# Pre-norm transformer block with causal attention and ReLU feed-forward

A Trainium2 kernel in raw Bass for eight cores, and a series of changes to it. Each change is traced through the code, then its result is given.

Each of eight cores handles one batch element of 2048 × 1024: the Vector engine normalizes rows, TensorE transposes them through `identb` into `arena`, and ScalarE evicts them into `lnf_sb`. Attention runs 320 steps over 8 head pairs, each step being `score` into two of banks 0 to 3, `Exp` into one of three `p_sb` slots, and `pv` with the ones columns of `v_all` producing the row sums. The next pair's `qk` matmuls are woven between the steps according to `FILL`, and the Vector engine evicts them into the double-buffered `qpair` and `kpair`. The output, scaled by the summed `wout`, is added to `x_sb`, and the feed-forward part then runs in four groups of 512 tokens through `h1_sb`. `wstage` holds `wout`, `wv`, `wqk` and `w1` in turn, and counted semaphores order the reuse of it and of the other buffers that engines share.

## The reference

~~~python
import numpy as np
import jax
import jax.numpy as jnp
def _softmax(x, axis=-1):
    return jax.nn.softmax(x, axis=axis)
def _gelu(x):
    return jax.nn.gelu(x, approximate=True)
def _silu(x):
    return jax.nn.silu(x)
def _sigmoid(x):
    return jax.nn.sigmoid(x)
def _layernorm(x, axis=-1, eps=1e-5):
    m = jnp.mean(x, axis=axis, keepdims=True)
    v = jnp.var(x, axis=axis, keepdims=True)
    return (x - m) / jnp.sqrt(v + eps)
def _scatter_add(tgt, idx, src, axis=0):
    return tgt.at[idx].add(src)
def _segment_sum(src, seg, n):
    return jax.ops.segment_sum(src, seg, n)
kernel_name = 'mk_seq_preln_d1_jaxref_1024_676e24'
def setup_inputs(seed: int = 0):
    np.random.seed(seed)
    _w = jnp.asarray
    def _L0_attn_setup():
        import jax, jax.numpy as jnp
        import numpy as np
        key = jax.random.key(seed)
        k1, k2, k3 = jax.random.split(key, 3)
        B, S, D, N = (2, 2048, 1024, 16)
        H = D // N
        x = jax.random.normal(k1, (B, S, D), dtype=jnp.float32)
        W_qkv = jax.random.normal(k2, (N, D, 3 * H), dtype=jnp.float32) / np.sqrt(D).astype(np.float32)
        W_out = jax.random.normal(k3, (N, H, D), dtype=jnp.float32) / np.sqrt(D).astype(np.float32)
        return {'x': x, 'W_qkv': W_qkv, 'W_out': W_out}
    _L0_attn_in = _L0_attn_setup()
    def _L0_ffn_setup():
        import jax, jax.numpy as jnp
        import numpy as np
        B, S, D = (4, 2048, 1024)
        N_EXPERTS, EXPERT_SIZE = (16, 256)
        WIDTH = N_EXPERTS * EXPERT_SIZE
        key = jax.random.key(seed)
        k_x, k_w1, k_w2, k_g = jax.random.split(key, 4)
        x = jax.random.normal(k_x, (B, S, D), dtype=jnp.float32)
        w1 = jax.random.normal(k_w1, (D, WIDTH), dtype=jnp.float32) / np.sqrt(D).astype(np.float32)
        b1 = jnp.zeros((WIDTH,), dtype=jnp.float32)
        w2 = jax.random.normal(k_w2, (WIDTH, D), dtype=jnp.float32) / np.sqrt(WIDTH).astype(np.float32)
        b2 = jnp.zeros((D,), dtype=jnp.float32)
        return {'x': x, 'w1': w1, 'b1': b1, 'w2': w2, 'b2': b2}
    _L0_ffn_in = _L0_ffn_setup()
    _d = {
        "L0_attn_x": _L0_attn_in["x"],
        "L0_attn_W_qkv": _L0_attn_in["W_qkv"],
        "L0_attn_W_out": _L0_attn_in["W_out"],
        "L0_ffn_w1": _L0_ffn_in["w1"],
        "L0_ffn_b1": _L0_ffn_in["b1"],
        "L0_ffn_w2": _L0_ffn_in["w2"],
        "L0_ffn_b2": _L0_ffn_in["b2"],
    }
    _x0 = _d["L0_attn_x"]
    _d["L0_attn_x"] = jax.random.normal(jax.random.fold_in(jax.random.key(seed), 1), (8, 2048, 1024), dtype=_x0.dtype)
    del _x0
    return _d
def reference(L0_attn_x, L0_attn_W_qkv, L0_attn_W_out, L0_ffn_w1, L0_ffn_b1, L0_ffn_w2, L0_ffn_b2):
    def _L0_attn_ref(x, W_qkv, W_out):
        import jax, jax.numpy as jnp
        import numpy as np
        B, S, D = x.shape
        head_dim = W_qkv.shape[-1] // 3
        qkv = jnp.einsum('bsd,ndh->bnsh', x, W_qkv)
        q, k, v = jnp.split(qkv, 3, axis=-1)
        scale = jnp.asarray(1.0 / np.sqrt(head_dim), dtype=x.dtype)
        attn = jnp.einsum('bnqh,bnkh->bnqk', q, k) * scale
        mask = jnp.asarray(-10000000000.0, dtype=x.dtype) * (1.0 - jnp.tril(jnp.ones((S, S), dtype=x.dtype)))
        attn = jax.nn.softmax(attn + mask, axis=-1)
        out = jnp.einsum('bnqk,bnkh->bnqh', attn, v)
        out = out.reshape(B, -1, S)
        return jnp.einsum('bds,nhd->bsd', out, W_out)
    def _L0_ffn_ref(x, w1, b1, w2, b2):
        import jax, jax.numpy as jnp
        import numpy as np
        B, S, D = (4, 2048, 1024)
        N_EXPERTS, EXPERT_SIZE = (16, 256)
        WIDTH = N_EXPERTS * EXPERT_SIZE
        h = jax.nn.relu(jnp.einsum('bsd,dw->bsw', x, w1) + b1)
        return jnp.einsum('bsw,wd->bsd', h, w2) + b2
    x = L0_attn_x
    x = x + _L0_attn_ref(_layernorm(x, axis=-1), L0_attn_W_qkv, L0_attn_W_out)
    x = x + _L0_ffn_ref(_layernorm(x, axis=-1), L0_ffn_w1, L0_ffn_b1, L0_ffn_w2, L0_ffn_b2)
    return x
~~~

## The kernel

This version passes the check below.

~~~python
import numpy as np
from contextlib import ExitStack
import concourse.bass as bass
import concourse.mybir as mybir
from concourse.bass_utils import run_bass_kernel_spmd
F32 = mybir.dt.float32
BF16 = mybir.dt.bfloat16
AF = mybir.ActivationFunctionType
ALU = mybir.AluOpType
AP = bass.AP
S = 2048
D = 1024
NH = 16
HD = 64
NPAIR = NH // 2
TC = 16
DC = 8
W1N = 4096
NWW = 32
TF = 512
NG = S // TF
EPS = 1e-5
NEG = -1e10
STEPS = [(qb, j) for qb in range(4) for j in range(4 * qb + 4)]
NST = len(STEPS)
NSTEP = NPAIR * NST
FILL = [8 if j == 0 else 0 if j == 4 * qb + 3 else 1 for qb, j in STEPS]
def step_cols(n):
    pair, si = divmod(n, NST)
    qb, j = STEPS[si]
    qlo = max(128 * j, 512 * qb)
    return pair, qb, j, qlo, 512 * (qb + 1) - qlo, qlo - 512 * qb
def is_last(n):
    qb, j = STEPS[n % NST]
    return j == 4 * qb + 3
def build_program():
    nc = bass.Bass("TRN2", target_bir_lowering=False)
    x_d = nc.dram_tensor("x", [S, D], F32, kind="ExternalInput")
    wqk_d = nc.dram_tensor("wqk", [NPAIR, 128, DC * 256], F32, kind="ExternalInput")
    wv_d = nc.dram_tensor("wv", [128, DC * D], F32, kind="ExternalInput")
    wout_d = nc.dram_tensor("wout", [NH, HD, D], F32, kind="ExternalInput")
    w1_d = nc.dram_tensor("w1", [D, W1N], F32, kind="ExternalInput")
    b1_d = nc.dram_tensor("b1", [128, NWW], F32, kind="ExternalInput")
    w2_d = nc.dram_tensor("w2", [W1N, D], F32, kind="ExternalInput")
    b2_d = nc.dram_tensor("b2", [1, D], F32, kind="ExternalInput")
    identf_d = nc.dram_tensor("identf", [128, 128], F32, kind="ExternalInput")
    maskd_d = nc.dram_tensor("maskd", [128, 128], F32, kind="ExternalInput")
    y_d = nc.dram_tensor("y", [S, D], F32, kind="ExternalOutput")
    w1b_d = nc.dram_tensor("w1b", [8, 128, DC * 512], BF16, kind="Internal")
    w2b_d = nc.dram_tensor("w2b", [128, NWW * D], BF16, kind="Internal")
    with ExitStack() as ctx:
        def sb(name, shape, dt):
            return ctx.enter_context(nc.sbuf_tensor(name, shape, dt))
        def sem(name):
            return ctx.enter_context(nc.semaphore(name))
        x_sb = sb("x_sb", [128, TC, D], F32)
        lnf_sb = sb("lnf_sb", [128, DC, S], BF16)
        wstage = sb("wstage", [128, 8, 1024], BF16)
        identb = sb("identb_sb", [128, 128], BF16)
        maskd = sb("maskd_sb", [128, 128], BF16)
        b1c_sb = sb("b1c_sb", [128, NWW], F32)
        ones_sb = sb("ones_sb", [128, 128], BF16)
        WB_sb = sb("WB_sb", [128, D], F32)
        WBp_sb = sb("WBp_sb", [128, NPAIR, HD], F32)
        with nc.sbuf_tensor("lntm_sb", [128, 4, D], BF16) as lntm_sb:
            pass
        osc_sb = sb("osc_sb", [128, 2, 1024], F32)
        bst_sb = sb("bst_sb", [128, 2, 12], F32)
        bag_sb = sb("bag_sb", [128, 16, 2], F32)
        rsd_sb = sb("rsd_sb", [128, 16, 2], F32)
        cst_sb = sb("cst_sb", [128, 1], F32)
        actx = ExitStack()
        def asb(name, shape, dt):
            return actx.enter_context(nc.sbuf_tensor(name, shape, dt))
        v_all = asb("v_all", [128, TC, NPAIR, 192], BF16)
        qpair = asb("qpair", [128, 2, S], BF16)
        kpair = asb("kpair", [128, 2, S], BF16)
        p_sb = asb("p_sb", [128, 3, 1024], BF16)
        rec_sb = asb("rec_sb", [128, 512], F32)
        t_sb = asb("t_sb", [128, TC, 128], BF16)
        actx.close()
        w2hi_sb = sb("w2hi_sb", [128, 16, D], BF16)
        h1_sb = sb("h1_sb", [128, NWW, TF], BF16)
        lnf2_sb = sb("lnf2_sb", [128, 2, DC, TF], BF16)
        arena = ctx.enter_context(nc.psum_tensor([128, 8, 512], F32))
        AR = 8 * 512
        def bankap(b, n=512, row0=0, rows=128):
            return AP(arena, row0 * AR + b * 512, [[AR, rows], [1, n]])
        def w2ap(ww, col):
            if ww < 16:
                return AP(lnf_sb, ww * D + col, [[16 * D, 128], [1, 512]])
            return AP(w2hi_sb, (ww - 16) * D + col, [[16 * D, 128], [1, 512]])
        def slotap(s, dims):
            return AP(wstage, s * 1024, [[8 * 1024, 128]] + dims)
        x_in = [sem(f"x_in{i}") for i in range(4)]
        cst_in, mask_in, b1_in = sem("cst_in"), sem("mask_in"), sem("b1_in")
        wout_in = [sem(f"wout_in{i}") for i in range(4)]
        wv_in = [sem(f"wv_in{i}") for i in range(8)]
        wqk_in = [sem(f"wqk_in{i}") for i in range(4)]
        w1_cast, w2_cast = sem("w1_cast"), sem("w2_cast")
        w1b_in = [sem(f"w1b_in{i}") for i in range(2)]
        w2b_in = [sem(f"w2b_in{i}") for i in range(4)]
        b2_in, y_out = sem("b2_in"), sem("y_out")
        pe_wb, pe_tp, pe_v, pe_qk = sem("pe_wb"), sem("pe_tp"), sem("pe_v"), sem("pe_qk")
        pe_s, pe_pv = sem("pe_s"), sem("pe_pv")
        pe_f1, pe_f2 = sem("pe_f1"), sem("pe_f2")
        act_sd, act_lnf, act_v = sem("act_sd"), sem("act_lnf"), sem("act_v")
        act_p, act_rec = sem("act_p"), sem("act_rec")
        dve_init, dve_wb, dve_st = sem("dve_init"), sem("dve_wb"), sem("dve_st")
        dve_rstd, dve_ln, dve_qk = sem("dve_rstd"), sem("dve_ln"), sem("dve_qk")
        dve_oc, dve_t = sem("dve_oc"), sem("dve_t")
        dve_h1, dve_y = sem("dve_h1"), sem("dve_y")
        pool_b2, pool_ones = sem("pool_b2"), sem("pool_ones")
        def sync(e):
            for q in range(4):
                if q > 0:
                    e.wait_ge(x_in[q - 1], 16)
                e.dma_start(
                    AP(x_sb, q * 4 * D, [[TC * D, 128], [D, 4], [1, D]]),
                    AP(x_d, q * 4 * 128 * D, [[D, 128], [128 * D, 4], [1, D]]),
                ).then_inc(x_in[q], 16)
            e.dma_start(b1c_sb[:, :], b1_d.ap()).then_inc(b1_in, 16)
            def w1_load(n):
                e.dma_start(
                    slotap(4 * (n % 2), [[1, DC * 512]]),
                    AP(w1b_d, (n % 8) * 128 * DC * 512, [[DC * 512, 128], [1, DC * 512]]),
                ).then_inc(w1b_in[n % 2], 16)
            e.wait_ge(w1_cast, 16 * 8)
            for n in range(2):
                e.wait_ge(pe_qk, 48 + 16 * n)
                w1_load(n)
            e.wait_ge(w2_cast, 16 * 8)
            for i in range(4):
                if i == 2:
                    e.wait_ge(pe_pv, NSTEP)
                buf = lnf_sb if i < 2 else w2hi_sb
                e.dma_start(
                    AP(buf, (i % 2) * 8 * D, [[16 * D, 128], [1, 8 * D]]),
                    AP(w2b_d, i * 8 * D, [[NWW * D, 128], [1, 8 * D]]),
                ).then_inc(w2b_in[i], 16)
            for g in range(NG):
                for n in range(8 * g + 2, min(8 * g + 10, 8 * NG)):
                    e.wait_ge(pe_f1, 4 * (n - 2) + 4)
                    w1_load(n)
                for i in range(8 * g, 8 * g + 8):
                    e.wait_ge(dve_y, i + 1)
                    e.dma_start(
                        AP(y_d, (i // 2) * 128 * D + 512 * (i % 2), [[D, 128], [1, 512]]),
                        x_sb[:, i // 2, 512 * (i % 2):512 * (i % 2) + 512],
                    ).then_inc(y_out, 16)
            e.wait_ge(b1_in, 16)
            for i in range(4):
                e.wait_ge(x_in[i], 16)
                e.wait_ge(w2b_in[i], 16)
            for i in range(2):
                e.wait_ge(w1b_in[i], 16 * 16)
            e.wait_ge(y_out, 16 * 8 * NG)
        def gpsimd(e):
            e.dma_start(identb[:, :], identf_d.ap()).then_inc(cst_in, 16)
            e.dma_start(maskd[:, :], maskd_d.ap()).then_inc(mask_in, 16)
            for k in range(4):
                if k == 0:
                    e.wait_ge(x_in[0], 16)
                e.dma_start(
                    slotap(2 * k, [[1024, 2], [1, 1024]]),
                    AP(wout_d, k * 256 * D, [[D, 128], [128 * D, 2], [1, D]]),
                ).then_inc(wout_in[k], 16)
            for dc in range(DC):
                e.wait_ge(pe_wb, dc // 2 + 1)
                e.dma_start(
                    slotap(dc, [[1, D]]), AP(wv_d, dc * D, [[DC * D, 128], [1, D]])
                ).then_inc(wv_in[dc], 16)
            e.memset(
                AP(v_all, 64, [[TC * NPAIR * 192, 128], [192, TC * NPAIR], [1, 64]]), 1.0
            ).then_inc(pool_ones)
            e.wait_ge(dve_wb, 1)
            e.dma_start(WB_sb[:, :], AP(b2_d, 0, [[0, 128], [1, D]])).then_inc(b2_in, 16)
            for n in range(NPAIR):
                if n == 0:
                    e.wait_ge(pe_v, TC)
                if n >= 4:
                    e.wait_ge(pe_qk, 8 * (n - 4) + 8)
                e.dma_start(
                    slotap(2 * (n % 4), [[1, DC * 256]]),
                    AP(wqk_d, n * 128 * DC * 256, [[DC * 256, 128], [1, DC * 256]]),
                ).then_inc(wqk_in[n % 4], 16)
                if n >= 4:
                    for k in range(2 * n - 8, 2 * n - 6):
                        e.dma_start(
                            AP(w1b_d, k * 128 * DC * 512, [[DC * 512, 128], [512, DC], [1, 512]]),
                            AP(w1_d, 512 * k, [[W1N, 128], [128 * W1N, DC], [1, 512]]),
                        ).then_inc(w1_cast, 16)
                        e.dma_start(
                            AP(w2b_d, 4 * k * D, [[NWW * D, 128], [D, 4], [1, D]]),
                            AP(w2_d, 4 * k * 128 * D, [[D, 128], [128 * D, 4], [1, D]]),
                        ).then_inc(w2_cast, 16)
            e.wait_ge(b2_in, 16)
            for c in range(TC):
                e.wait_ge(dve_ln, TC + c + 1)
                e.tensor_add(x_sb[:, c, :], x_sb[:, c, :], WB_sb[:, :]).then_inc(pool_b2)
            e.wait_ge(cst_in, 16)
            e.wait_ge(mask_in, 16)
            e.wait_ge(w1_cast, 16 * 8)
            e.wait_ge(w2_cast, 16 * 8)
            for i in range(4):
                e.wait_ge(wout_in[i], 16)
            for i in range(8):
                e.wait_ge(wv_in[i], 16)
            for i in range(4):
                e.wait_ge(wqk_in[i], 32)
        def tensor(e):
            def transposes(buf, bank):
                for dc in range(DC):
                    mm = e.matmul(
                        AP(arena, bank * 512 + dc * 128, [[AR, 128], [1, 128]]),
                        lntm_sb[:, buf, dc * 128:(dc + 1) * 128], identb[:, :],
                        start=True, stop=True, skip_group_check=True)
                mm.then_inc(pe_tp)
            def v_chunk(c):
                e.wait_ge(act_lnf, c + 1)
                if c == 1:
                    e.wait_ge(dve_wb, 1)
                if c >= 2:
                    e.wait_ge(act_v, c - 1)
                for h in range(2):
                    for dc in range(DC):
                        if c == 0 and h == 0:
                            e.wait_ge(wv_in[dc], 16)
                        mm = e.matmul(
                            bankap(4 + 2 * (c % 2) + h),
                            lnf_sb[:, dc, c * 128:(c + 1) * 128],
                            wstage[:, dc, h * 512:(h + 1) * 512],
                            start=(dc == 0), stop=(dc == DC - 1),
                            skip_group_check=True)
                mm.then_inc(pe_v)
            def qk(pair, m):
                ch, dc = divmod(m, DC)
                g, isk, done = ch // 2, ch % 2, 8 * pair + ch
                if m == 0:
                    e.wait_ge(wqk_in[pair % 4], 16 * (pair // 4 + 1))
                if dc == 0 and done >= 2:
                    e.wait_ge(dve_qk, done - 1)
                mm = e.matmul(
                    bankap(6 + isk),
                    AP(wstage, (pair % 4) * 2048 + dc * 256 + isk * 128,
                       [[8 * 1024, 128], [1, 128]]),
                    lnf_sb[:, dc, g * 512:(g + 1) * 512],
                    start=(dc == 0), stop=(dc == DC - 1), skip_group_check=True)
                if dc == DC - 1:
                    mm.then_inc(pe_qk)
            def score(n):
                pair, qb, j, qlo, w, off = step_cols(n)
                pr, bank = pair % 2, 2 * (n % 2)
                if j == 0:
                    e.wait_ge(dve_qk, 8 * pair + 2 * qb + 2)
                for h in range(2):
                    mm = e.matmul(
                        AP(arena, (bank + h) * 512 + off, [[AR, 128], [1, w]]),
                        kpair[h * 64:(h + 1) * 64, pr, j * 128:(j + 1) * 128],
                        qpair[h * 64:(h + 1) * 64, pr, qlo:qlo + w],
                        start=True, stop=True, skip_group_check=True)
                if qlo == 128 * j:
                    if n == 0:
                        e.wait_ge(mask_in, 16)
                    for h in range(2):
                        mm = e.matmul(
                            AP(arena, (bank + h) * 512 + off, [[AR, 128], [1, 128]]),
                            maskd[:, :], identb[:, :],
                            start=False, stop=True, skip_group_check=True)
                mm.then_inc(pe_s)
            def pv(n):
                pair, qb, j, _, w, off = step_cols(n)
                for h in range(2):
                    mm = e.matmul(
                        AP(arena, (4 + h) * 512 + off, [[AR, 128], [1, w]]),
                        v_all[:, j, pair, 64 * h:64 * h + 128],
                        AP(p_sb, (n % 3) * 1024 + h * 512, [[3 * 1024, 128], [1, w]]),
                        start=(j == 0), stop=(j == 4 * qb + 3), skip_group_check=True)
                mm.then_inc(pe_pv)
            e.wait_ge(dve_init, 1)
            for kc in range(DC):
                if kc % 2 == 0:
                    e.wait_ge(wout_in[kc // 2], 16)
                for h in range(2):
                    mm = e.matmul(
                        bankap(6 + h), ones_sb[:, 0:128],
                        wstage[:, kc, h * 512:(h + 1) * 512],
                        start=(kc == 0), stop=(kc == DC - 1), skip_group_check=True)
                if kc % 2 == 1:
                    mm.then_inc(pe_wb)
            e.wait_ge(cst_in, 16)
            for c in range(TC):
                e.wait_ge(dve_ln, c + 1)
                if c >= 2:
                    e.wait_ge(act_lnf, c - 1)
                transposes(c % 4, 2 * (c % 2))
                if c >= 2:
                    v_chunk(c - 2)
            v_chunk(TC - 2)
            v_chunk(TC - 1)
            e.wait_ge(act_lnf, TC)
            e.wait_ge(act_v, TC)
            for m in range(64):
                qk(0, m)
            score(0)
            score(1)
            e.wait_ge(pool_ones, 1)
            for n in range(NSTEP):
                pair, qb, j, _, _, _ = step_cols(n)
                m = sum(FILL[:n % NST])
                fill = range(m, m + FILL[n % NST]) if pair + 1 < NPAIR else ()
                e.wait_ge(act_p, n + 1)
                if n + 2 < NSTEP:
                    score(n + 2)
                if j == 0:
                    for m in fill:
                        qk(pair + 1, m)
                    if n > 0:
                        e.wait_ge(dve_oc, 2 * (4 * pair + qb))
                pv(n)
                if j > 0:
                    for m in fill:
                        qk(pair + 1, m)
            e.wait_ge(dve_oc, 8 * NPAIR)
            for t in range(4):
                e.wait_ge(dve_ln, TC + t + 1)
                if t >= 2:
                    e.wait_ge(act_lnf, TC + t - 1)
                transposes(t, 4 + 2 * (t % 2))
            for g in range(NG):
                e.wait_ge(act_lnf, TC + 4 * g + 4)
                for ww in range(NWW):
                    n = NWW * g + ww
                    if ww % 4 == 0:
                        e.wait_ge(w1b_in[(n // 4) % 2], 16 * (n // 8 + 1))
                    if n >= 4:
                        e.wait_ge(dve_h1, n - 3)
                    for dc in range(DC):
                        mm = e.matmul(
                            bankap(ww % 4, TF),
                            AP(wstage, 4 * ((n // 4) % 2) * 1024 + dc * 512 + (ww % 4) * 128,
                               [[8 * 1024, 128], [1, 128]]),
                            lnf2_sb[:, g % 2, dc, :],
                            start=(dc == 0), stop=(dc == DC - 1), skip_group_check=True)
                    mm.then_inc(pe_f1)
                    if g + 1 < NG and ww in (16, 18, 20, 22):
                        t = (ww - 16) // 2
                        e.wait_ge(dve_ln, TC + 4 * (g + 1) + t + 1)
                        if t > 0:
                            e.wait_ge(act_lnf, TC + 4 * (g + 1) + t)
                        transposes(t, 4)
                for i in range(8 * g, 8 * g + 8):
                    c2, dh = (i // 2) % 4, i % 2
                    if i >= 2:
                        e.wait_ge(dve_y, i - 1)
                    for ww in range(NWW):
                        if i == 0 and ww % 8 == 0:
                            e.wait_ge(w2b_in[ww // 8], 16)
                        if i == 8 * g and ww >= 28:
                            e.wait_ge(dve_h1, NWW * g + ww + 1)
                        mm = e.matmul(
                            bankap(6 + dh), h1_sb[:, ww, 128 * c2:128 * c2 + 128],
                            w2ap(ww, 512 * dh),
                            start=(ww == 0), stop=(ww == NWW - 1), skip_group_check=True)
                    mm.then_inc(pe_f2)
        def scalar(e):
            def std(k, i0):
                e.wait_ge(dve_st, 4 * k + 4)
                e.activation(
                    AP(rsd_sb, i0 * 2, [[32, 128], [2, 4]]),
                    AP(bag_sb, i0 * 2 + 1, [[32, 128], [2, 4]]),
                    AF.Sqrt, bias=cst_sb[:, 0:1]).then_inc(act_sd)
            def lnf_evict(idx, dst, bank):
                e.wait_ge(pe_tp, idx + 1)
                e.activation(
                    dst, AP(arena, bank * 512, [[AR, 128], [128, 8], [1, 128]]),
                    AF.Identity).then_inc(act_lnf)
            def v_evict(c):
                e.wait_ge(pe_v, c + 1)
                e.activation(
                    AP(v_all, c * NPAIR * 192,
                       [[TC * NPAIR * 192, 128], [192, NPAIR], [128, 2], [1, HD]]),
                    AP(arena, (4 + 2 * (c % 2)) * 512,
                       [[AR, 128], [128, NPAIR], [64, 2], [1, HD]]),
                    AF.Identity).then_inc(act_v)
            e.wait_ge(dve_init, 2)
            std(0, 0)
            for c in range(TC):
                if c % 4 == 0 and c < 12:
                    std(c // 4 + 1, c + 4)
                lnf_evict(c, lnf_sb[:, :, c * 128:c * 128 + 128], 2 * (c % 2))
                if c >= 2:
                    v_evict(c - 2)
            v_evict(TC - 2)
            v_evict(TC - 1)
            def reciprocal(ep):
                e.wait_ge(dve_oc, 2 * ep + 2)
                if ep >= 1:
                    e.wait_ge(dve_t, ep)
                e.activation(rec_sb[0:64, :], osc_sb[64:128, ep % 2, 0:512], AF.Ln)
                e.activation(rec_sb[64:128, :], osc_sb[0:64, ep % 2, 512:1024], AF.Ln)
                e.drain()
                e.activation(rec_sb[:, :], rec_sb[:, :], AF.Exp, scale=-1.0).then_inc(act_rec)
            ep = 0
            for n in range(NSTEP):
                _, _, _, _, w, off = step_cols(n)
                e.wait_ge(pe_s, n + 1)
                if n >= 3:
                    e.wait_ge(pe_pv, n - 2)
                e.activation(
                    AP(p_sb, (n % 3) * 1024, [[3 * 1024, 128], [512, 2], [1, w]]),
                    AP(arena, 2 * (n % 2) * 512 + off, [[AR, 128], [512, 2], [1, w]]),
                    AF.Exp, scale=0.125).then_inc(act_p)
                if n >= 3 and is_last(n - 3):
                    reciprocal(ep)
                    ep += 1
            reciprocal(ep)
            for g in range(NG):
                std(4 + g, 4 * (g % 2))
                for t in range(4):
                    lnf_evict(
                        TC + 4 * g + t, lnf2_sb[:, g % 2, :, t * 128:t * 128 + 128],
                        4 + 2 * (t % 2) if g == 0 else 4)
        def vector(e):
            def stats(src, idx):
                pb = idx % 2
                e.drain()
                e.bn_stats(bst_sb[:, pb, 0:6], x_sb[:, src, 0:512])
                e.bn_stats(bst_sb[:, pb, 6:12], x_sb[:, src, 512:1024])
                e.drain()
                e.bn_aggr(bag_sb[:, idx, :], bst_sb[:, pb, :]).then_inc(dve_st)
            def rstd(k, i0):
                e.drain()
                e.wait_ge(act_sd, k + 1)
                e.reciprocal(
                    AP(rsd_sb, i0 * 2 + 1, [[32, 128], [2, 4]]),
                    AP(rsd_sb, i0 * 2, [[32, 128], [2, 4]])).then_inc(dve_rstd)
            def normalize(k, src, idx, buf, used):
                if used > 0:
                    e.wait_ge(pe_tp, used)
                e.drain()
                e.wait_ge(dve_rstd, k + 1)
                e.tensor_scalar(
                    lntm_sb[:, buf, :], x_sb[:, src, :],
                    bag_sb[:, idx, 0:1], rsd_sb[:, idx, 1:2],
                    op0=ALU.subtract, op1=ALU.mult).then_inc(dve_ln)
            def qk_evict(pair, ch):
                dst = kpair if ch % 2 else qpair
                g = ch // 2
                e.wait_ge(pe_qk, 8 * pair + ch + 1)
                e.tensor_copy(
                    dst[:, pair % 2, g * 512:(g + 1) * 512], bankap(6 + ch % 2)
                ).then_inc(dve_qk)
            def o_copy(n):
                pair, qb, _, _, _, _ = step_cols(n)
                ep = 4 * pair + qb
                e.wait_ge(pe_pv, n + 1)
                for h in range(2):
                    e.tensor_copy(
                        osc_sb[:, ep % 2, h * 512:(h + 1) * 512], bankap(4 + h)
                    ).then_inc(dve_oc)
            def o_finish(ep):
                pair, qb = divmod(ep, 4)
                e.wait_ge(act_rec, ep + 1)
                e.tensor_mul(
                    AP(rec_sb, 0, [[512, 128], [32, 16], [1, 32]]),
                    AP(rec_sb, 0, [[512, 128], [32, 16], [1, 32]]),
                    AP(WBp_sb, pair * HD + 16 * qb, [[NPAIR * HD, 128], [1, 16], [0, 32]]))
                e.drain()
                for h in range(2):
                    for par in range(2):
                        e.tensor_mul(
                            AP(t_sb, par * 64 * TC * 128 + h * 64 + 16 * qb,
                               [[TC * 128, 64], [128, TC], [1, 16]]),
                            AP(osc_sb, h * 64 * 2048 + (ep % 2) * 1024 + h * 512 + par,
                               [[2048, 64], [2, TC], [32, 16]]),
                            AP(rec_sb, h * 64 * 512 + par, [[512, 64], [2, TC], [32, 16]]))
                e.drain()
                xs = AP(x_sb, 128 * pair + 16 * qb, [[TC * D, 128], [D, TC], [64, 2], [1, 16]])
                e.tensor_add(
                    xs, xs,
                    AP(t_sb, 16 * qb, [[TC * 128, 128], [128, TC], [64, 2], [1, 16]]),
                ).then_inc(dve_t)
            e.memset(ones_sb[:, :], 1.0).then_inc(dve_init)
            e.memset(cst_sb[:, 0:1], EPS).then_inc(dve_init)
            e.wait_ge(pe_wb, 4)
            e.tensor_copy(
                WBp_sb[0:64, :, :], AP(arena, 6 * 512, [[AR, 64], [128, NPAIR], [1, HD]]))
            e.tensor_copy(
                WBp_sb[64:128, :, :],
                AP(arena, 64 * AR + 6 * 512 + 64, [[AR, 64], [128, NPAIR], [1, HD]])
            ).then_inc(dve_wb)
            for q in range(5):
                if q < 4:
                    e.wait_ge(x_in[q], 16)
                    for c in range(4 * q, 4 * q + 4):
                        stats(c, c)
                    rstd(q, 4 * q)
                if q > 0:
                    for c in range(4 * q - 4, 4 * q):
                        normalize(q - 1, c, c, c % 4, c - 3)
            for ch in range(8):
                qk_evict(0, ch)
            ep = 0
            for n in range(NSTEP):
                pair, si = divmod(n, NST)
                if n >= 4 and is_last(n - 4):
                    o_finish(ep)
                    ep += 1
                if pair + 1 < NPAIR:
                    for ch in range(sum(FILL[:si]) // DC, sum(FILL[:si + 1]) // DC):
                        qk_evict(pair + 1, ch)
                if is_last(n):
                    o_copy(n)
            e.drain()
            o_finish(ep)
            for t in range(4):
                stats(t, t)
            rstd(4, 0)
            for t in range(4):
                normalize(4, t, t, t, TC)
            e.wait_ge(b1_in, 16)
            for g in range(NG):
                i0 = 4 * ((g + 1) % 2)
                for ww in range(NWW):
                    e.wait_ge(pe_f1, NWW * g + ww + 1)
                    e.tensor_scalar(
                        h1_sb[:, ww, :], bankap(ww % 4, TF), b1c_sb[:, ww:ww + 1], 0.0,
                        op0=ALU.add, op1=ALU.max).then_inc(dve_h1)
                    if g + 1 < NG:
                        if ww in (1, 3, 5, 7):
                            t = ww // 2
                            stats(4 * (g + 1) + t, i0 + t)
                        if ww == 9:
                            rstd(5 + g, i0)
                        if ww in (11, 12, 13, 14):
                            t = ww - 11
                            normalize(5 + g, 4 * (g + 1) + t, i0 + t, t, TC + 4 * g + 4)
                for i in range(8 * g, 8 * g + 8):
                    c, dh = i // 2, i % 2
                    e.wait_ge(pe_f2, i + 1)
                    if dh == 0:
                        e.wait_ge(pool_b2, c + 1)
                    e.tensor_add(
                        x_sb[:, c, 512 * dh:512 * dh + 512], bankap(6 + dh),
                        x_sb[:, c, 512 * dh:512 * dh + 512]).then_inc(dve_y)
        with nc.Block() as block:
            block.sync(sync)
            block.gpsimd(gpsimd)
            block.tensor(tensor)
            block.vector(vector)
            block.scalar(scalar)
    return nc
def kernel(L0_attn_x, L0_attn_W_qkv, L0_attn_W_out, L0_ffn_w1, L0_ffn_b1,
           L0_ffn_w2, L0_ffn_b2):
    x = np.ascontiguousarray(np.asarray(L0_attn_x, dtype=np.float32))
    wqkv = np.ascontiguousarray(np.asarray(L0_attn_W_qkv, dtype=np.float32))
    wqk = np.ascontiguousarray(
        wqkv[:, :, :128].reshape(NPAIR, 2, DC, 128, 2, HD).transpose(0, 3, 2, 4, 1, 5)
    ).reshape(NPAIR, 128, DC * 256)
    wv = np.ascontiguousarray(
        wqkv[:, :, 128:].reshape(NH, DC, 128, HD).transpose(2, 1, 0, 3)
    ).reshape(128, DC * D)
    wout = np.ascontiguousarray(np.asarray(L0_attn_W_out, dtype=np.float32))
    w1 = np.ascontiguousarray(np.asarray(L0_ffn_w1, dtype=np.float32))
    b1 = np.ascontiguousarray(np.asarray(L0_ffn_b1, dtype=np.float32).reshape(NWW, 128).T)
    w2 = np.ascontiguousarray(np.asarray(L0_ffn_w2, dtype=np.float32))
    b2 = np.ascontiguousarray(np.asarray(L0_ffn_b2, dtype=np.float32)).reshape(1, -1)
    identf = np.eye(128, dtype=np.float32)
    maskd = np.triu(np.full((128, 128), NEG, dtype=np.float32), 1)
    nc = build_program()
    in_maps = []
    for b in range(8):
        in_maps.append({
            "x": np.ascontiguousarray(x[b]),
            "wqk": wqk, "wv": wv, "wout": wout, "w1": w1, "b1": b1,
            "w2": w2, "b2": b2, "identf": identf, "maskd": maskd,
        })
    res = run_bass_kernel_spmd(nc, in_maps, core_ids=list(range(8)))
    out = np.stack([np.asarray(r["y"]) for r in res.results], axis=0)
    return out
~~~

## The check

Each version is built for the chip and then run in the instruction-level simulator with its race detector on. The run must end, and the outputs must be finite and agree with the reference within bounds. A version can fail by a data race (a PSUM bank conflict among them), a semaphore race, a deadlock, NaN or inf, wrong values, a read of memory that it has not written, or a refusal by the build. The simulator fills memory that was never written with NaN and refuses most reads of bytes that still belong to an earlier tile.

## Change 1, to the kernel above

~~~diff
--- before.py
+++ after.py
@@ -127,7 +127,7 @@
                 ).then_inc(w1b_in[n % 2], 16)
             e.wait_ge(w1_cast, 16 * 8)
             for n in range(2):
-                e.wait_ge(pe_qk, 48 + 16 * n)
+                e.wait_ge(pe_qk, 24 + 8 * n)
                 w1_load(n)
             e.wait_ge(w2_cast, 16 * 8)
             for i in range(4):
@@ -179,7 +179,7 @@
                 if n == 0:
                     e.wait_ge(pe_v, TC)
                 if n >= 4:
-                    e.wait_ge(pe_qk, 8 * (n - 4) + 8)
+                    e.wait_ge(pe_qk, 4 * (n - 4) + 4)
                 e.dma_start(
                     slotap(2 * (n % 4), [[1, DC * 256]]),
                     AP(wqk_d, n * 128 * DC * 256, [[DC * 256, 128], [1, DC * 256]]),
~~~

The change halves the `pe_qk` counts that `sync` awaits before the first two `w1_load` calls and that `gpsimd` awaits before reloading a `wqk` slot for pairs 4 to 7. Two things are to be checked: whether `qk` has finished reading pair `n - 4` from its `wstage` slot before the reload writes it, and whether each early `w1_load` writes only slots whose last `qk` read is over.

`qk` increments `pe_qk` once per chunk, under `if dc == DC - 1:`, and the 64 matmuls of a pair form 8 chunks. Pair `p` has therefore finished with its slots only at a count of 8p + 8. The load of `n = 4` writes `slotap(2 * (n % 4), [[1, DC * 256]])`, which is slots 0 and 1, the ones that pair 0 reads. Its wait, `e.wait_ge(pe_qk, 4 * (n - 4) + 4)`, asks for 4.

Four increments cover `m` from 0 to 31. Chunks 4 to 7, `m` from 32 to 63, read the same 2048 columns again for `g` of 2 and 3. The only other wait here, `pe_v` at `TC`, precedes all of pair 0. The load for pair 4 can overwrite the weights while `qk(0, 32)` reads them, which is a data race.

`w1_load(0)` writes slots 0 to 3, last read by pair 5 at a count of 48, yet awaits 24: a second fault. It is met later, because `e.wait_ge(w1_cast, 16 * 8)` needs casts that `gpsimd` issues after the load of pair 7.

Verdict: it fails with a data race.

Result: the version failed with a data race.

~~~text
RaceCondition: Single-core race (core 0)
WRITE(wstage) without proper synchronization with prior op READ(wstage) which is PE instruction #433, but this WRITE is only synchronized with PE instructions through #432. The current op is SDMA packets on SWDGE queue 0 (qPoolDynamic) engines 0,1,2,3,4,5,6,7,8,9,10,11,12,13,14,15 (#19 on engine 0).
Prior Instruction I-827 :  PE Matmult out=[dt.float32@arena_43_set+3072:[[4096, 128], [1, 512]]] in=[dt.bfloat16@lnf_sb_set+1024:[[16384, 128], [1, 512]], dt.bfloat16@wstage_set:[[8192, 128], [1, 128]]] start_tensor_calc=True stop_tensor_calc=False tile_size=(128, 128) tile_position=(0, 0) 
[cut]
~~~

## Change 2, to the kernel above

~~~diff
--- before.py
+++ after.py
@@ -108,7 +108,7 @@
         act_p, act_rec = sem("act_p"), sem("act_rec")
         dve_init, dve_wb, dve_st = sem("dve_init"), sem("dve_wb"), sem("dve_st")
         dve_rstd, dve_ln, dve_qk = sem("dve_rstd"), sem("dve_ln"), sem("dve_qk")
-        dve_oc, dve_t = sem("dve_oc"), sem("dve_t")
+        dve_oc, dve_t, dve_mask = sem("dve_oc"), sem("dve_t"), sem("dve_mask")
         dve_h1, dve_y = sem("dve_h1"), sem("dve_y")
         pool_b2, pool_ones = sem("pool_b2"), sem("pool_ones")
         def sync(e):
@@ -127,7 +127,7 @@
                 ).then_inc(w1b_in[n % 2], 16)
             e.wait_ge(w1_cast, 16 * 8)
             for n in range(2):
-                e.wait_ge(pe_qk, 48 + 16 * n)
+                e.wait_ge(pe_qk, 24 + 8 * n)
                 w1_load(n)
             e.wait_ge(w2_cast, 16 * 8)
             for i in range(4):
~~~

The change declares a semaphore `dve_mask` that nothing uses and lowers the `pe_qk` counts awaited before the first two `w1_load` calls from 48 and 64 to 24 and 32. Two things are to be checked: whether the `wqk` loads into the `wstage` slots have landed before `w1_load` writes them, and whether `qk` has made its last read of those slots by then.

`gpsimd` issues the `wqk` loads of pairs 4 to 7 and the casts on one queue, and the last two casts into `w1b` follow the load of `n = 7`. The Trainium skill (DMA: Bandwidth & Descriptors) says that all 16 engines post the increment of such a DMA, each only after its earlier writes. `e.wait_ge(w1_cast, 16 * 8)` takes all 8 casts, so these loads have landed.

The same wait carries a count of reads: `n = 7` awaited `pe_qk` at 8 × 3 + 8 = 32 before those casts, so the awaited 24 adds nothing. `w1_load(0)` writes 4096 columns, slots 0 to 3, which by then hold pairs 4 and 5. With 8 increments a pair, pair 4 reads slots 0 and 1 after count 32, and pair 5 ends its reads of slots 2 and 3 at 48.

At 32 no increment of pair 4 is in. `sync` may overwrite slot 0 while `qk` of pair 4 reads it during pair 3's steps. `w1_load(1)` has the same fault on slots 4 to 7, last read at 64, but is issued second.

Verdict: it fails with a data race.

Result: the version failed with a data race.

~~~text
RaceCondition: Single-core race (core 0)
WRITE(wstage) without proper synchronization with prior op READ(wstage) which is PE instruction #1279, but this WRITE is only synchronized with PE instructions through #1234. The current op is SDMA packets on HWDGE queue of SP (qSPDynamicHW) engines 0,1,2,3,4,5,6,7,8,9,10,11,12,13,14,15 (#5 on engine 0).
Prior Instruction I-1860 :  PE Matmult out=[dt.float32@arena_43_set+3072:[[4096, 128], [1, 512]]] in=[dt.bfloat16@lnf_sb_set+512:[[16384, 128], [1, 512]], dt.bfloat16@wstage_set:[[8192, 128], [1, 128]]] start_tensor_calc=True stop_tensor_calc=False tile_size=(128, 128) tile_position=(0, 0) 
[cut]
~~~

## Change 3, to the kernel above

~~~diff
--- before.py
+++ after.py
@@ -20,7 +20,7 @@
 TF = 512
 NG = S // TF
 EPS = 1e-5
-NEG = -1e10
+MASKBIG = 3e38
 STEPS = [(qb, j) for qb in range(4) for j in range(4 * qb + 4)]
 NST = len(STEPS)
 NSTEP = NPAIR * NST
@@ -33,6 +33,11 @@
 def is_last(n):
     qb, j = STEPS[n % NST]
     return j == 4 * qb + 3
+def is_diag(n):
+    qb, j = STEPS[n % NST]
+    return j >= 4 * qb
+def diags(n):
+    return 16 * (n // NST) + sum(is_diag(i) for i in range(n % NST))
 def build_program():
     nc = bass.Bass("TRN2", target_bir_lowering=False)
     x_d = nc.dram_tensor("x", [S, D], F32, kind="ExternalInput")
@@ -108,7 +113,7 @@
         act_p, act_rec = sem("act_p"), sem("act_rec")
         dve_init, dve_wb, dve_st = sem("dve_init"), sem("dve_wb"), sem("dve_st")
         dve_rstd, dve_ln, dve_qk = sem("dve_rstd"), sem("dve_ln"), sem("dve_qk")
-        dve_oc, dve_t = sem("dve_oc"), sem("dve_t")
+        dve_oc, dve_t, dve_mask = sem("dve_oc"), sem("dve_t"), sem("dve_mask")
         dve_h1, dve_y = sem("dve_h1"), sem("dve_y")
         pool_b2, pool_ones = sem("pool_b2"), sem("pool_ones")
         def sync(e):
@@ -259,17 +264,11 @@
                         kpair[h * 64:(h + 1) * 64, pr, j * 128:(j + 1) * 128],
                         qpair[h * 64:(h + 1) * 64, pr, qlo:qlo + w],
                         start=True, stop=True, skip_group_check=True)
-                if qlo == 128 * j:
-                    if n == 0:
-                        e.wait_ge(mask_in, 16)
-                    for h in range(2):
-                        mm = e.matmul(
-                            AP(arena, (bank + h) * 512 + off, [[AR, 128], [1, 128]]),
-                            maskd[:, :], identb[:, :],
-                            start=False, stop=True, skip_group_check=True)
                 mm.then_inc(pe_s)
             def pv(n):
                 pair, qb, j, _, w, off = step_cols(n)
+                if is_diag(n):
+                    e.wait_ge(dve_mask, diags(n + 1))
                 for h in range(2):
                     mm = e.matmul(
                         AP(arena, (4 + h) * 512 + off, [[AR, 128], [1, w]]),
@@ -451,6 +450,12 @@
                 e.tensor_copy(
                     dst[:, pair % 2, g * 512:(g + 1) * 512], bankap(6 + ch % 2)
                 ).then_inc(dve_qk)
+            def mask(n):
+                e.wait_ge(act_p, n + 1)
+                p = AP(p_sb, (n % 3) * 1024, [[3 * 1024, 128], [512, 2], [1, 128]])
+                e.tensor_tensor(
+                    p, p, AP(maskd, 0, [[128, 128], [0, 2], [1, 128]]), op=ALU.min
+                ).then_inc(dve_mask)
             def o_copy(n):
                 pair, qb, _, _, _, _ = step_cols(n)
                 ep = 4 * pair + qb
@@ -502,8 +507,11 @@
             for ch in range(8):
                 qk_evict(0, ch)
             ep = 0
+            e.wait_ge(mask_in, 16)
             for n in range(NSTEP):
                 pair, si = divmod(n, NST)
+                if is_diag(n):
+                    mask(n)
                 if n >= 4 and is_last(n - 4):
                     o_finish(ep)
                     ep += 1
@@ -567,7 +575,7 @@
     w2 = np.ascontiguousarray(np.asarray(L0_ffn_w2, dtype=np.float32))
     b2 = np.ascontiguousarray(np.asarray(L0_ffn_b2, dtype=np.float32)).reshape(1, -1)
     identf = np.eye(128, dtype=np.float32)
-    maskd = np.triu(np.full((128, 128), NEG, dtype=np.float32), 1)
+    maskd = np.triu(np.full((128, 128), MASKBIG, dtype=np.float32))
     nc = build_program()
     in_maps = []
     for b in range(8):
~~~

The change drops the mask matmuls from `score` and instead has the Vector engine take the minimum of each diagonal block of `p_sb` with a new triangular `maskd`. Two things are to be checked: whether `maskd` zeroes exactly the future keys and leaves the other weights unchanged, and whether the `act_p` and `dve_mask` waits order `Exp`, `mask` and `pv` on each slot without a cycle.

`score` puts keys on partitions and queries on columns, and on a diagonal step `qlo` is 128j, so each head's first 128 columns in the slot are queries 128j to 128j + 127. `np.triu` leaves 3e38 where column ≥ row and 0 below. The minimum turns every later key's positive `Exp` into 0. 3e38 is finite in bf16 and the scaled scores spread by about 1, so every other weight passes unchanged. `vector` awaits `mask_in` before the loop.

`mask(n)` awaits `act_p` at n + 1, so `Exp` of step n is over. `diags(n + 1)` counts the masks through step n, 16 a pair, so `pv(n)` on a diagonal step follows `mask(n)`. `Exp` of step n + 3 awaits `pe_pv` at n + 1, which is `pv(n)`, and thus follows both.

In its loop, ahead of `mask(n)`, `vector` has only work of steps through n − 1: earlier masks, evictions of chunks already issued, `o_copy` after an earlier `pv`, and an `o_finish` whose reciprocal stands before `Exp` of step n − 1. `Exp` of step n needs `score(n)` and `pv(n - 3)`. None of these needs `pv(n)`, so no circle forms.

Verdict: it passes the check.

Result: the version passed the check.

## Change 4, on top of change 3

~~~diff
--- before.py
+++ after.py
@@ -267,8 +267,6 @@
                 mm.then_inc(pe_s)
             def pv(n):
                 pair, qb, j, _, w, off = step_cols(n)
-                if is_diag(n):
-                    e.wait_ge(dve_mask, diags(n + 1))
                 for h in range(2):
                     mm = e.matmul(
                         AP(arena, (4 + h) * 512 + off, [[AR, 128], [1, w]]),
~~~

The change removes from `pv` the wait on `dve_mask` that preceded its matmuls on diagonal steps. Two things are to be checked: whether `pv(n)` reads the diagonal block of `p_sb` only after `mask(n)` has written it, and whether the `Exp` of step `n + 3` writes that slot only after `mask(n)` has finished with it.

`mask(n)` starts with `e.wait_ge(act_p, n + 1)` and rewrites the first 128 columns of both heads in slot n % 3. The `tensor` loop also awaits `e.wait_ge(act_p, n + 1)` before `pv(n)` reads that slot. Step 0 is diagonal. Between that wait and `pv(0)` TensorE issues `score(2)`, which awaits nothing further, and eight `qk` matmuls of pair 1, whose first awaits `dve_qk` at 7. That count comes from the evictions of pair 0, which `vector` runs before its loop and so before `mask(0)`.

`dve_mask` is still incremented, but no engine awaits it. `pv(0)` and `mask(0)` are both released by the same `Exp`, and nothing orders the read of the diagonal block against its rewriting. That is a data race, and weights of later keys can enter the sums.

`Exp` of step 3 writes slot 0 after `pe_s` at 4 and `pe_pv` at 1. `pv(0)` no longer implies `mask(0)`, so this write is unordered against the mask as well. It is met second, because it waits for `pv(0)` to finish.

Verdict: it fails with a data race.

Result: the version failed with a data race.

~~~text
RaceCondition: Single-core race (core 0)
READ(p_sb) without proper synchronization with prior op WRITE(p_sb) which is DVE instruction #81, but this READ is only synchronized with DVE instructions through #79.
Prior Instruction I-5632 : DVE TensorTensor out=[dt.bfloat16@p_sb_set:[[3072, 128], [512, 2], [1, 128]]] in=[dt.bfloat16@p_sb_set:[[3072, 128], [512, 2], [1, 128]], dt.bfloat16@maskd_sb_set:[[128, 128], [0, 2], [1, 128]]] op=AluOpType.min  update:S[dve_mask]++1
Current Instruction I-881 :  PE Matmult out=[dt.float32@arena_43_set+2048:[[4096, 128], [1, 512]]] in=[dt.bfloat16@p_sb_set:[[3072, 128], [1, 512]], dt.bfloat16@v_all_set:[[24576, 128], [1, 128]]] start_tensor_calc=True stop_tensor_calc=False tile_size=(128, 128) tile_position=(0, 0) 
~~~

## Change 5, on top of change 3

~~~diff
--- before.py
+++ after.py
@@ -264,6 +264,14 @@
                         kpair[h * 64:(h + 1) * 64, pr, j * 128:(j + 1) * 128],
                         qpair[h * 64:(h + 1) * 64, pr, qlo:qlo + w],
                         start=True, stop=True, skip_group_check=True)
+                if qlo == 128 * j:
+                    if n == 0:
+                        e.wait_ge(mask_in, 16)
+                    for h in range(2):
+                        mm = e.matmul(
+                            AP(arena, (bank + h) * 512 + off, [[AR, 128], [1, 128]]),
+                            maskd[:, :], identb[:, :],
+                            start=False, stop=True, skip_group_check=True)
                 mm.then_inc(pe_s)
             def pv(n):
                 pair, qb, j, _, w, off = step_cols(n)
~~~

The change puts the matmuls of `maskd` with `identb` back into `score` on diagonal steps, while `mask` still applies its minimum to `p_sb`. Two things are to be checked: whether the values these matmuls add in `arena` leave every permitted score with its correct `Exp`, and whether the minimum in `mask` then gives `pv` the correct weight for every key of the diagonal block.

`maskd` now holds 3e38 where column ≥ row, its diagonal included. A matmul with `maskd[:, :]` stationary and `identb[:, :]` moving yields the transpose, so partition p (key) and column c (query) receive the element in row c, column p. That is 3e38 for every p ≥ c: all later keys and each query's own key, 128 × 129 / 2 = 8256 elements per head.

With `start=False` these are added to the scores that the matmul before left in `arena`. The sums stay finite in fp32, but `AF.Exp, scale=0.125` then takes about 3.75e37, while the exponential leaves fp32's range just under 89. The permitted own key, like every later key, becomes inf. Step 0 is diagonal, so the first `Exp` already writes non-finite values.

`mask(n)` awaits `act_p` at n + 1, so it runs only after that `Exp`. Its minimum would give 0 for later keys but 3e38 for the own key, where `maskd` has its diagonal, and that weight would swamp all others in `pv`. This second fault is never reached before the non-finite `Exp`.

Verdict: it produces NaN or inf.

Result: the version produced NaN or inf.

~~~text
NonfiniteError: dt.float32@arena_43_set:[[4096, 128], [1, 1024]]_acted has 16512 nonfinite elements, 12.59765625%
~~~
